# A change to a kernel

A Trainium2 kernel in raw Bass. Each change is traced through the code before it is run; then its result is given, and at the end why.

## The inputs

From the reference program:

~~~python
kernel_name = 'mk_adaln_d1_jaxref_r8_6c6236'
_drawn_inputs = setup_inputs
def setup_inputs(seed: int=0):
    np.random.seed(seed)
    _w = jnp.asarray
    def _L0_attn_setup():
        import jax, jax.numpy as jnp
        import numpy as np
        HEADS = 16
        DIM_HEAD = 64
        key = jax.random.key(seed)
        k1, k2, k3, k4 = jax.random.split(key, 4)
        B, T, D = (4, 128, 128)
        x = jax.random.normal(k1, (B, T, D), dtype=jnp.float32)
        w_qkv = jax.random.normal(k2, (3 * HEADS * DIM_HEAD, D), dtype=jnp.float32) * (1.0 / np.sqrt(D))
        w_out = jax.random.normal(k3, (D, HEADS * DIM_HEAD), dtype=jnp.float32) * (1.0 / np.sqrt(HEADS * DIM_HEAD))
        rel_bias = jax.random.normal(k4, (2 * 128 - 1, HEADS), dtype=jnp.float32) * 0.02
        return {'x': x, 'w_qkv': w_qkv, 'w_out': w_out, 'rel_bias': rel_bias}
    _L0_attn_in = _L0_attn_setup()
    def _L0_ffn_setup():
        import jax, jax.numpy as jnp
        import numpy as np
        BLOCK = 16
        _GRID = jnp.array([0.0, 0.5, 1.0, 1.5, 2.0, 3.0, 4.0, 6.0], dtype=jnp.float32)
        _MID = jnp.array([0.25, 0.75, 1.25, 1.75, 2.5, 3.5, 5.0], dtype=jnp.float32)
        def fp4_quant_dequant(x):
            shape = x.shape
            xb = x.reshape(shape[:-1] + (shape[-1] // BLOCK, BLOCK))
            scale = jnp.max(jnp.abs(xb), axis=-1, keepdims=True) / 6.0
            scale = jnp.maximum(scale, jnp.float32(1e-12))
            xn = xb / scale
            idx = jnp.searchsorted(_MID, jnp.abs(xn))
            q = _GRID[idx] * jnp.sign(xn) * scale
            return q.reshape(shape)
        def fp4_linear(x, w):
            xq = fp4_quant_dequant(x)
            wq = fp4_quant_dequant(w)
            return jnp.einsum('bsk,nk->bsn', xq, wq)
        key = jax.random.key(seed)
        k1, k2, k3, k4 = jax.random.split(key, 4)
        H, I = (128, 352)
        x = jax.random.normal(k1, (4, 512, H), dtype=jnp.float32)
        w_gate = jax.random.normal(k2, (I, H), dtype=jnp.float32) * 0.02
        w_up = jax.random.normal(k3, (I, H), dtype=jnp.float32) * 0.02
        w_down = jax.random.normal(k4, (H, I), dtype=jnp.float32) * 0.02
        return {'x': x, 'w_gate': w_gate, 'w_up': w_up, 'w_down': w_down}
    _L0_ffn_in = _L0_ffn_setup()
    _L0_c = _w((lambda *s: np.random.randn(*s).astype(np.float32) * 0.05)(4, 128))
    _L0_wmod = _w((lambda *s: np.random.randn(*s).astype(np.float32) * 0.05)(128, 6 * 128) * 128 ** (-0.5))
    _d = {'L0_attn_x': _L0_attn_in['x'], 'L0_attn_w_qkv': _L0_attn_in['w_qkv'], 'L0_attn_w_out': _L0_attn_in['w_out'], 'L0_attn_rel_bias': _L0_attn_in['rel_bias'], 'L0_ffn_w_gate': _L0_ffn_in['w_gate'], 'L0_ffn_w_up': _L0_ffn_in['w_up'], 'L0_ffn_w_down': _L0_ffn_in['w_down'], 'L0_c': _L0_c, 'L0_wmod': _L0_wmod}
    _x0 = _d['L0_attn_x']
    _d['L0_attn_x'] = jax.random.normal(jax.random.fold_in(jax.random.key(seed), 1), (4, 1024, 128), dtype=_x0.dtype)
    del _x0
    return _d
def setup_inputs(seed=0):
    import zlib
    import numpy as np
    out = dict(_drawn_inputs(seed))
    spreads = {}
    factors = {'L0_attn_rel_bias': 27.081, 'L0_ffn_w_gate': 8.0, 'L0_ffn_w_up': 8.0, 'L0_ffn_w_down': 8.0}
    for name, (base, spread) in spreads.items():
        noise = np.random.default_rng([zlib.crc32(name.encode()), seed]).standard_normal(out[name].shape)
        drawn = base * np.exp(spread * noise) if base else spread * noise
        out[name] = jnp.asarray(drawn.astype(out[name].dtype))
    for name, factor in factors.items():
        out[name] = (out[name] * factor).astype(out[name].dtype)
    return out
~~~

## The kernel

This version passes the check below. Parts that the changes do not touch are left out, as marked.

~~~python
from contextlib import ExitStack
import numpy as np
import concourse.bass as bass
from concourse import mybir
F32 = mybir.dt.float32
F32R = mybir.dt.float32r
U32 = mybir.dt.uint32
ALU = mybir.AluOpType
ACT = mybir.ActivationFunctionType
AX = mybir.AxisListType
P = 128
B, T, D = 4, 1024, 128
H, DH = 16, 64
I = 352
TILES = B * T // P
QT = T // P
# ... lines 17 to 20 left out
GROUPS = STEPS // GROUP
HALF = T // 2
N_BIAS = 255
CORNER = 2 * P
STRIP = CORNER + T
QSCALE = float(DH) ** -0.5
LN_EPS = 1e-5
BIG = 3.0e38
SCORE_RING = 4
EXP_LAG = 1
T_LAG = 2
PV_LAG = 6
PV_TILES = ((0, 1), (2, 3), (4, 5), (6, 7))
OT_LAG = PV_LAG + 4
# ... lines 35 to 41 stand in the diff
        BANK_USES[_s] = ("y", (_s - Y_LAG) // GROUP)
PROJECT = [BANK_USES[s] for s in sorted(BANK_USES) if BANK_USES[s][0] != "y"]
LAST_V = max(s for s in BANK_USES if BANK_USES[s][0] == "v")
Y_BEFORE = sum(1 for s in BANK_USES if BANK_USES[s][0] == "y" and BANK_USES[s][1] < 0)
BLOCK = 16
ROUND_SCALE = 0.75 * 2.0 ** 22
ROUND_BIAS = 1.125 * 2.0 ** 22
BELOW = 1.0 - 2.0 ** -23
EXPONENT = 0x7F800000
IC = -(-I // P)
REST = I - (IC - 1) * P
W_COLS = 2 * IC * D + I
def positive(count):
    return not isinstance(count, int) or count > 0
def uses_before(u, s):
    slots = [t for t in sorted(BANK_USES) if t < s]
    if isinstance(u, int) and u == 0:
        return len(PROJECT) + sum(1 for t in slots if BANK_USES[t][0] != "y" or BANK_USES[t][1] >= 0)
    base = len(BANK_USES) * u + (len(PROJECT) - Y_BEFORE)
    if isinstance(u, int) and u == UNITS - 1:
        inside = sum(1 for t in slots if BANK_USES[t][0] == "y")
        return base + inside + sum(1 for t in range(STEPS, s) if (t - Y_LAG) % GROUP == 0)
    return base + len(slots)
# ... lines 65 to 85 left out
def live(u, index):
    return index >= 0 or not (isinstance(u, int) and u == 0)
def ln2_batch(u, s, when):
    if isinstance(u, int):
        b, rest = divmod(STEPS * (u - LN2_UNIT) + s - when, STEPS)
        if rest == 0 and 0 <= b < B - 1:
            return b
    return None
def blocks(ap):
    return ap.rearrange("p (b k) -> p b k", k=BLOCK)
def wide(scale, n):
    return scale.unsqueeze(2).to_broadcast([P, n, BLOCK])
def prepare(nc, x_in, c_t, wmod, bias_t, corners, wqkv_t, w_gate, w_up, w_down, sb):
    with ExitStack() as ctx:
        def sbuf(name, shape, dt=F32):
            return ctx.enter_context(nc.sbuf_tensor(name, shape, dt))
        def sem(name):
            return ctx.enter_context(nc.semaphore(name))
# ... lines 104 to 109 left out
        stats = sbuf("stats", [P, TILES, 6])
        moments = sbuf("moments", [P, TILES, 2])
        rstd = sbuf("rstd", [P, 2, TILES])
# ... lines 113 to 122 left out
        x, hT, gates, ident, w_gu, w_dn = (sb[n] for n in ("x", "hT", "gates", "ident", "w_gu", "w_dn"))
# ... lines 124 to 136 left out
        root_ready = sem("root_ready")
# ... lines 138 to 140 left out
        dve_order = sem("dve_order")
# ... lines 142 to 324 left out
def attention(nc, wqkv_t, wout_t, corners, sb, ln2):
    with ExitStack() as ctx:
        def sbuf(name, shape, dt=F32):
            return ctx.enter_context(nc.sbuf_tensor(name, shape, dt))
        def sem(name):
            return ctx.enter_context(nc.semaphore(name))
        x, hT, gates, ident = sb["x"], sb["hT"], sb["gates"], sb["ident"]
# ... lines 332 to 360 left out
        bank_written = sem("bank_written")
        part_hi = sem("part_hi")
        h_copied = sem("h_copied")
# ... lines 364 to 378 left out
        dve_passed = sem("dve_passed")
        added = sem("added")
        with nc.Block() as block:
# ... lines 382 to 409 left out
            def _(pool):
# ... lines 411 to 418 left out
                def gate_wout(n):
# ... lines 420 to 427 left out
                    for a in range(2):
                        at = (n % 2) * 2 * D + a * D
# ... lines 430 to 432 left out
                def residual(n, j):
                    group = GROUPS * n + j
                    pool.wait_ge(y_scaled, group + 1)
                    if group > 0:
                        pool.wait_ge(added, group)
                    first = (n % B) * QT + (j % 2) * GROUP
                    tiles = x[:, first:first + GROUP, :].rearrange("p t d -> p (t d)")
                    nc.gpsimd.tensor_tensor(tiles, tiles, y_out[:, :], ALU.add).then_inc(added, 1)
                pool.sem_inc(w_in_place, 1)
                load_strip(0, 0)
                load_strip(0, 1)
                gate_wout(0)
                for n in range(UNITS):
                    hp, b = n // B, n % B
                    if n > 0:
                        if b == B - 1 and hp < PAIRS - 1:
# ... lines 449 to 460 stand in the diff
                        load_strip(hp + 1, 0)
                    residual(n, 0)
                    if b == B - 2 and hp < PAIRS - 1:
# ... lines 464 to 481 stand in the diff
                    what, half = use
                    cols = slice(half * HALF, (half + 1) * HALF)
                    act.wait_ge(bank_written, before + 1)
                    if what in ("q", "k"):
                        if use == ("q", 0) and not (isinstance(n, int) and n == 0):
                            act.wait_ge(qk_placed[0], 96 * n)
                            act.wait_ge(qk_placed[1], 96 * n)
                        part = 0 if what == "q" else 2
                        nc.scalar.activation(stage[:, part, cols], bank[:, :], ACT.Copy,
                                             scale=QSCALE if what == "q" else 1.0).then_inc(part_hi, 1)
                    else:
                        if half == 0 and not (isinstance(n, int) and n == 0):
                            act.wait_ge(v_placed[0], 16 * n)
                            act.wait_ge(v_placed[1], 16 * n)
                        nc.scalar.activation(
                            v_stage[:, :, 4 * half:4 * half + 4, 0:DH].rearrange("p a k d -> p k a d"),
                            bank[:, :].rearrange("p (k a d) -> p k a d", k=4, a=2),
                            ACT.Copy).then_inc(part_hi, 1)
                def slot(u, s):
# ... lines 501 to 505 left out
                    if i % GROUP == 0 and live(u, i) and i // GROUP < GROUPS:
# ... lines 507 to 510 left out
                        nc.scalar.activation(o_t[:, :], o_ps[:, :],
                                             ACT.Copy).then_inc(o_t_done, 1)
                    i = s - EXP_LAG
                    if live(u, i) and i < STEPS:
# ... lines 515 to 517 left out
                        nc.scalar.activation(scores[:, r, :], scores[:, r, :], ACT.Exp, scale=-1.0,
                                             bias=low[:, r:r + 1], accum_out=row_sum[:, i:i + 1]).then_inc(exped, 1)
# ... lines 520 to 550 left out
            def _(dve):
# ... lines 552 to 569 left out
                def slot(u, s):
                    g = STEPS * u + s
                    if s < STEPS:
# ... lines 573 to 578 left out
                        dve.sem_inc(dve_passed, 1)
                        first = min((QT - 1 - qt) * P, CORNER)
                        nc.vector.tensor_tensor_reduce(
                            out=scores[:, r, :], in0=s_ps[:, s % 2, :], in1=strip[a][:, first:first + T],
                            scale=-1.0, scalar=BIG, op0=ALU.add, op1=ALU.min,
                            accum_out=low[:, r:r + 1]).then_inc(biased, 1)
                    i = s - T_LAG
                    if live(u, i) and i < STEPS:
                        for h in range(2):
                            dve.wait_ge(p_hi_done, 2 * (g - T_LAG) + h + 1)
                            q = i % GROUP
                            at = ((i // GROUP) % 2, slice(4 * h, 4 * h + 4), slice(q * P, (q + 1) * P))
                            nc.vector.tensor_tensor(
                                p_lo[:, at[0], at[1], at[2]],
                                pt_ps[:, h, :].rearrange("p (k q) -> p k q", k=4),
                                p_hi[:, at[0], at[1], at[2]].bitcast(F32),
                                ALU.subtract).then_inc(p_lo_done, 1)
                    i = s - INV_LAG
                    if i % GROUP == 0 and live(u, i) and i // GROUP < GROUPS:
                        j = (i // GROUP) % GROUPS
                        if positive(GROUPS * u + i // GROUP - 1):
                            dve.wait_ge(y_scaled, GROUPS * u + i // GROUP - 1)
                        nc.vector.reciprocal(row_inv[:, j % 2, :],
                                             row_sum[:, j * GROUP:(j + 1) * GROUP]).then_inc(inverted, 1)
# ... lines 603 to 620 stand in the diff
            @block.tensor
            def _(pe):
                def bank_read(u, s):
                    unit, t = u, s - 1
                    while True:
                        if t < 0:
# ... lines 627 to 632 left out
                        if kind == "y":
                            return y_scaled, GROUPS * unit + index + 1
                        t -= 1
                def project(n, use):
                    what, half = use
                    if what == "v":
                        if half == 0:
                            pe.wait_ge(h_copied, 16 * n + 16)
# ... lines 641 to 651 left out
                def slot(u, s):
# ... lines 653 to 699 left out
                    if i % GROUP == 0 and live(u, i) and i // GROUP < GROUPS:
# ... lines 701 to 706 left out
                        ring = (unit % 2 if i >= 0 else (u + 1) % 2) * (2 * D)
# ... lines 708 to 711 left out
                        last.then_inc(bank_written, 1)
# ... lines 713 to 716 left out
                first = [s for s in sorted(BANK_USES) if BANK_USES[s][0] != "y"]
                for s in first:
                    if s != first[0]:
                        pe.wait_ge(*bank_read(-1, s))
                    project(0, BANK_USES[s])
                units(pe, slot, Y_LAG)
class SecondNorm:
    def __init__(self, nc, ctx, sb):
        def sbuf(name, shape):
            return ctx.enter_context(nc.sbuf_tensor(name, shape, F32))
        def sem(name):
            return ctx.enter_context(nc.semaphore(name))
        self.nc, self.x, self.gates = nc, sb["x"], sb["gates"]
        self.h = sb["hT"][:, :].rearrange("p (t d) -> p t d", d=D)
        self.stats = sbuf("stats2", [P, QT, 6])
        self.moment = sbuf("moments2", [P, B, QT, 2])
        self.rstd = sbuf("rstd2", [P, B, 2, QT])
# ... lines 734 to 744 stand in the diff
        self.exponent_ready = sem("ln2_exponent_ready")
        self.quantised = sem("ln2_quantised")
    def tiles(self, b):
# ... lines 748 to 803 stand in the diff
            dve.wait_ge(self.quantised, 2 * b + half)
        values = self.flat(b)[:, half * HALF:(half + 1) * HALF]
        self.nc.vector.tensor_scalar(self.exponent[:, :].bitcast(U32), values.bitcast(U32), EXPONENT, None,
                                     ALU.bitwise_and).then_inc(self.exponent_ready, 1)
    def quantise(self, pool, b, half):
        values = self.flat(b)[:, half * HALF:(half + 1) * HALF]
        scale = self.scale[:, 1, half * HALF // BLOCK:(half + 1) * HALF // BLOCK]
        pool.wait_ge(self.exponent_ready, 2 * b + half + 1)
        self.nc.gpsimd.tensor_scalar(self.exponent[:, :], self.exponent[:, :], ROUND_SCALE, ROUND_BIAS,
                                     ALU.mult, ALU.add).then_inc(self.round_order, 1)
        done = 3 * (2 * b + half)
        for k, op in ((1, ALU.add), (2, ALU.subtract)):
            pool.wait_ge(self.round_order, done + k)
            self.nc.gpsimd.tensor_tensor(values, values, self.exponent[:, :], op).then_inc(self.round_order, 1)
        pool.wait_ge(self.round_order, done + 3)
        self.nc.gpsimd.tensor_tensor(blocks(values), blocks(values), wide(scale, HALF // BLOCK),
                                     ALU.mult).then_inc(self.quantised, 1)
def ffn(nc, out, sb, ln2):
# ... lines 822 to 830 stand in the diff
        def sbuf(name, shape, dt=F32):
            return ctx.enter_context(nc.sbuf_tensor(name, shape, dt))
        def sem(name):
            return ctx.enter_context(nc.semaphore(name))
        h, w_gu = ln2.h, sb["w_gu"]
        w_dn = sbuf("w_dn_gated", [P, B * IC * D])
# ... lines 837 to 845 stand in the diff
            return ctx.enter_context(nc.psum_tensor(name, [P, banks, 512], F32))
# ... lines 847 to 852 stand in the diff
        gate_done = sem("gate_done")
        up_done = sem("up_done")
        silu_done = sem("silu_done")
        hid_done = sem("hid_done")
        tile_order = sem("tile_order")
        hid_split = sem("hid_split")
# ... lines 859 to 880 stand in the diff
                with sync.Fori(0, TILES // 4) as m:
                    sync.wait_ge(out_done, 2 * m + 2)
                    sync.dma_start(out[bass.ds(4 * m, 4)].rearrange("t p d -> p t d"),
                                   x[:, bass.ds(4 * m, 4), :]).then_inc(stored, 16)
                sync.wait_ge(stored, 16 * (TILES // 4))
            @block.gpsimd
            def _(pool):
                for b in range(B):
                    nc.gpsimd.tensor_tensor(
                        w_dn[:, b * IC * D:(b * IC + IC - 1) * D].rearrange("p (c d) -> p c d", d=D),
                        sb["w_dn"][:, 0:(IC - 1) * D].rearrange("p (c d) -> p c d", d=D),
                        gates[:, 3, b, :].unsqueeze(1).to_broadcast([P, IC - 1, D]), ALU.mult).then_inc(w_ready, 1)
                pool.wait_ge(w_ready, B)
                nc.gpsimd.tensor_tensor(
                    w_dn[0:REST, :].rearrange("p (b c d) -> p b c d", b=B, c=IC)[:, :, IC - 1, :],
# ... lines 896 to 991 stand in the diff
                        dve.wait_ge(tile_order, LINKS * n + 1)
# ... lines 993 to 1076 stand in the diff
def block_kernel(nc, x_in, wqkv_t, wout_t, bias_t, w_gate, w_up, w_down, c_t, wmod, out):
    with ExitStack() as ctx:
        sb = {
            "x": ctx.enter_context(nc.sbuf_tensor("x_sb", [P, TILES, D], F32)),
            "gates": ctx.enter_context(nc.sbuf_tensor("gates", [P, 4, B, D], F32)),
            "w_gu": ctx.enter_context(nc.sbuf_tensor("w_gu", [P, 2 * I], F32)),
            "w_dn": ctx.enter_context(nc.sbuf_tensor("w_dn", [P, IC * D], F32)),
            "ident": ctx.enter_context(nc.sbuf_tensor("ident", [P, P], F32)),
        }
        sb["hT"] = ctx.enter_context(nc.sbuf_tensor("hT", [P, B * T], F32))
        corners = nc.dram_tensor("corners", (H, P, CORNER), F32, kind="Internal").ap()
        ln2 = SecondNorm(nc, ctx, sb)
        with nc.sbuf_tensor("w_pair", [P, 3, P], F32) as w_pair:
# ... lines 1090 to 1113 left out
~~~

## The check

Each version is built for the chip and then run in the instruction-level simulator with its race detector on. The run must end, and the outputs must be finite and agree with the reference within bounds. A version can fail by a data race, a semaphore race, a deadlock, NaN or inf, wrong values, a read of memory that it has not written, or a refusal by the build. The simulator fills memory that was never written with NaN and refuses most reads of bytes that still belong to an earlier tile. The race detector takes semaphore waits and drains, with what follows from them, as order. Queue order serves between TensorE's matmuls and transposes, except in the row-tile case below; on another engine it does not order a compute instruction's write after an earlier compute instruction's read, whatever the distance. It also counts as data races, when nothing orders them, two engines on one PSUM bank and 32-partition quadrant, reads included; two matmuls from different row tiles of one tiling mode into one bank and quadrant; and two Pool instructions in which different Q7 cores both read or both write the same 16 partitions, the cores being counted from each operand's start partition. A wait on an engine's compute instruction covers its earlier compute instructions. Most reads of SBUF or PSUM bytes last written under another tensor's name are refused, padding included.

## Change 1, to the kernel above

~~~diff
--- before.py
+++ after.py
@@ -35,7 +35,8 @@
 INV_LAG = PV_LAG + 4
 Y_LAG = PV_LAG + 5
 LN2_UNIT = UNITS - B + 1
-LN2_MOMENTS, LN2_ROOT, LN2_INVERSE, LN2_SCALES, LN2_EXPONENTS = 9, 10, 12, 17, (21, 25)
+LN2_STATS, LN2_MOMENTS, LN2_ROOT, LN2_NORMALISE = (9, 10, 11, 12), 13, 14, (15, 16)
+LN2_LARGEST, LN2_SCALES, LN2_EXPONENTS = (20, 21), 22, (25, 28)
 BANK_USES = {4: ("q", 0), 5: ("q", 1), 6: ("k", 0), 8: ("k", 1), 10: ("v", 0), 12: ("v", 1)}
 for _s in range(STEPS):
     if (_s - Y_LAG) % GROUP == 0:
@@ -449,12 +450,10 @@
                             pool.wait_ge(w_loaded, 16 * (hp + 1))
                             pool.sem_inc(w_in_place, 1)
                         residual(n - 1, 2)
-                        if n > LN2_UNIT:
-                            ln2.divide(pool, n - LN2_UNIT - 1)
                         residual(n - 1, 3)
                         if n > LN2_UNIT:
+                            ln2.divide(nc.gpsimd, pool, n - LN2_UNIT - 1)
                             ln2.quantise(pool, n - LN2_UNIT - 1, 0)
-                            ln2.quantise(pool, n - LN2_UNIT - 1, 1)
                     if n < UNITS - 1:
                         gate_wout(n + 1)
                     if b == B - 1 and hp < PAIRS - 1:
@@ -464,18 +463,15 @@
                         pool.wait_ge(bank_written, uses_before(n, LAST_V) + 1)
                         nc.gpsimd.dma_start(w_pair[:, :, :],
                                             wqkv_t[:, :, (hp + 1) * P:(hp + 2) * P]).then_inc(w_loaded, 16)
+                    if n > LN2_UNIT:
+                        ln2.quantise(pool, n - LN2_UNIT - 1, 1)
+                    residual(n, 1)
                     if n >= LN2_UNIT:
-                        pool.wait_ge(bank_written, uses_before(n - 2, LAST_V) + 1)
-                        pool.wait_ge(h_copied, 16 * n)
-                        ln2.modulate(pool, n - LN2_UNIT)
-                    residual(n, 1)
+                        ln2.modulate(nc.gpsimd, pool, n - LN2_UNIT)
                     if b == B - 1 and hp < PAIRS - 1:
                         load_strip(hp + 1, 1)
                 residual(UNITS - 1, 2)
-                ln2.divide(pool, B - 2)
                 residual(UNITS - 1, 3)
-                ln2.quantise(pool, B - 2, 0)
-                ln2.quantise(pool, B - 2, 1)
             @block.scalar
             def _(act):
                 def project(n, use, before):
@@ -603,18 +599,29 @@
                     use = BANK_USES.get(s)
                     if use and use[0] != "y" and not (isinstance(u, int) and u == UNITS - 1):
                         project(u + 1, use, uses_before(u, s))
+                    for quarter in range(4):
+                        b = ln2_batch(u, s, LN2_STATS[quarter])
+                        if b is not None:
+                            dve.wait_ge(added, GROUPS * (LN2_UNIT + b))
+                            ln2.statistics(b, quarter)
                     b = ln2_batch(u, s, LN2_MOMENTS)
                     if b is not None:
-                        dve.wait_ge(added, GROUPS * (LN2_UNIT + b))
                         ln2.moments(dve, b)
-                    for when, step in ((LN2_INVERSE, ln2.inverse), (LN2_SCALES, ln2.scales)):
-                        b = ln2_batch(u, s, when)
+                    for half in range(2):
+                        b = ln2_batch(u, s, LN2_NORMALISE[half])
                         if b is not None:
-                            step(dve, b)
-                    for half in range(2):
+                            dve.wait_ge(bank_written, uses_before(LN2_UNIT - 2 + b, LAST_V) + 1)
+                            dve.wait_ge(h_copied, 16 * (LN2_UNIT + b))
+                            ln2.normalise(dve, b, half)
+                        b = ln2_batch(u, s, LN2_LARGEST[half])
+                        if b is not None:
+                            ln2.largest(dve, b, half)
                         b = ln2_batch(u, s, LN2_EXPONENTS[half])
                         if b is not None:
                             ln2.exponents(dve, b, half)
+                    b = ln2_batch(u, s, LN2_SCALES)
+                    if b is not None:
+                        ln2.scales(dve, b)
                 for k, use in enumerate(PROJECT):
                     project(0, use, k)
                 units(dve, slot, Y_LAG)
@@ -734,11 +741,12 @@
         self.exponent = sbuf("exponent2", [P, HALF])
         self.scale = sbuf("scale2", [P, 2, T // BLOCK])
         self.dve_order = sem("ln2_dve_order")
-        self.pool_order = sem("ln2_pool_order")
         self.round_order = sem("ln2_round_order")
         self.var_ready = sem("ln2_var_ready")
         self.root_ready = sem("ln2_root_ready")
         self.rstd_ready = sem("ln2_rstd_ready")
+        self.normalised = sem("ln2_normalised")
+        self.inverse_ready = sem("ln2_inverse_ready")
         self.modulated = sem("ln2_modulated")
         self.scales_ready = sem("ln2_scales_ready")
         self.divided = sem("ln2_divided")
@@ -748,56 +756,59 @@
         return slice(b * QT, (b + 1) * QT)
     def flat(self, b):
         return self.h[:, self.tiles(b), :].rearrange("p t d -> p (t d)")
+    def statistics(self, b, quarter):
+        for t in range(2 * quarter, 2 * quarter + 2):
+            self.nc.vector.bn_stats(self.stats[:, t, :], self.x[:, b * QT + t, :]).then_inc(self.dve_order, 1)
     def moments(self, dve, b):
-        for t in range(QT):
-            last = self.nc.vector.bn_stats(self.stats[:, t, :], self.x[:, b * QT + t, :])
-        last.then_inc(self.dve_order, 1)
-        dve.wait_ge(self.dve_order, 4 * b + 1)
+        dve.wait_ge(self.dve_order, (QT + 4) * b + QT)
         for t in range(QT):
             last = self.nc.vector.bn_aggr(self.moment[:, b, t, :], self.stats[:, t, :])
         last.then_inc(self.dve_order, 1)
-        dve.wait_ge(self.dve_order, 4 * b + 2)
+        dve.wait_ge(self.dve_order, (QT + 4) * b + QT + 1)
         self.nc.vector.tensor_scalar(self.rstd[:, b, 0, :], self.moment[:, b, :, 1], LN_EPS, None,
                                      ALU.add).then_inc(self.var_ready, 1)
     def root(self, act, b):
         act.wait_ge(self.var_ready, b + 1)
         self.nc.scalar.activation(self.rstd[:, b, 0, :], self.rstd[:, b, 0, :],
                                   ACT.Sqrt).then_inc(self.root_ready, 1)
-    def inverse(self, dve, b):
-        dve.wait_ge(self.root_ready, b + 1)
-        self.nc.vector.reciprocal(self.rstd[:, b, 1, :], self.rstd[:, b, 0, :]).then_inc(self.rstd_ready, 1)
-    def modulate(self, pool, b):
-        pool.wait_ge(self.rstd_ready, b + 1)
-        for t in range(QT):
-            last = self.nc.gpsimd.tensor_scalar(self.h[:, b * QT + t, :], self.x[:, b * QT + t, :],
+    def normalise(self, dve, b, half):
+        if half == 0:
+            dve.wait_ge(self.root_ready, b + 1)
+            self.nc.vector.reciprocal(self.rstd[:, b, 1, :], self.rstd[:, b, 0, :]).then_inc(self.rstd_ready, 1)
+            dve.wait_ge(self.rstd_ready, b + 1)
+        for t in range(half * QT // 2, (half + 1) * QT // 2):
+            last = self.nc.vector.tensor_scalar(self.h[:, b * QT + t, :], self.x[:, b * QT + t, :],
                                                 self.moment[:, b, t, 0:1], self.rstd[:, b, 1, t:t + 1],
                                                 ALU.subtract, ALU.mult)
-        last.then_inc(self.pool_order, 1)
-        pool.wait_ge(self.pool_order, 3 * b + 1)
+        last.then_inc(self.normalised, 1)
+    def modulate(self, engine, handle, b):
+        handle.wait_ge(self.normalised, 2 * b + 2)
         h = self.h[:, self.tiles(b), :]
-        for k, op, done in ((2, ALU.mult, self.pool_order), (1, ALU.add, self.modulated)):
-            self.nc.gpsimd.tensor_tensor(h, h, self.gates[:, k, b, :].unsqueeze(1).to_broadcast([P, QT, D]),
-                                         op).then_inc(done, 1)
+        for k, op in ((2, ALU.mult), (1, ALU.add)):
+            engine.tensor_tensor(h, h, self.gates[:, k, b, :].unsqueeze(1).to_broadcast([P, QT, D]),
+                                 op).then_inc(self.modulated, 1)
             if k == 2:
-                pool.wait_ge(self.pool_order, 3 * b + 2)
-    def scales(self, dve, b):
-        dve.wait_ge(self.modulated, b + 1)
+                handle.wait_ge(self.modulated, 2 * b + 1)
+    def largest(self, dve, b, half):
+        dve.wait_ge(self.modulated, 2 * b + 2)
         if b > 0:
             dve.wait_ge(self.quantised, 2 * b)
+        part = slice(half * HALF // BLOCK, (half + 1) * HALF // BLOCK)
+        self.nc.vector.tensor_reduce(self.scale[:, 0, part], blocks(self.flat(b)[:, half * HALF:(half + 1) * HALF]),
+                                     axis=AX.X, op=ALU.max, apply_absolute_value=True).then_inc(self.dve_order, 1)
+    def scales(self, dve, b):
         inverse, scale = self.scale[:, 0, :], self.scale[:, 1, :]
-        self.nc.vector.tensor_reduce(inverse, blocks(self.flat(b)), axis=AX.X, op=ALU.max,
-                                     apply_absolute_value=True).then_inc(self.dve_order, 1)
-        dve.wait_ge(self.dve_order, 4 * b + 3)
+        dve.wait_ge(self.dve_order, (QT + 4) * b + QT + 3)
         self.nc.vector.tensor_scalar(scale, inverse, 1.0 / 6.0, 1e-12, ALU.mult,
                                      ALU.max).then_inc(self.dve_order, 1)
-        dve.wait_ge(self.dve_order, 4 * b + 4)
-        self.nc.vector.reciprocal(inverse, scale).then_inc(self.scales_ready, 1)
-    def divide(self, pool, b):
-        pool.wait_ge(self.scales_ready, b + 1)
-        self.nc.gpsimd.tensor_scalar(self.flat(b), self.flat(b), BELOW, None, ALU.mult).then_inc(self.pool_order, 1)
-        pool.wait_ge(self.pool_order, 3 * b + 3)
-        self.nc.gpsimd.tensor_tensor(blocks(self.flat(b)), blocks(self.flat(b)),
-                                     wide(self.scale[:, 0, :], T // BLOCK), ALU.mult).then_inc(self.divided, 1)
+        dve.wait_ge(self.dve_order, (QT + 4) * b + QT + 4)
+        self.nc.vector.reciprocal(inverse, scale).then_inc(self.inverse_ready, 1)
+        dve.wait_ge(self.inverse_ready, b + 1)
+        self.nc.vector.tensor_scalar(inverse, inverse, BELOW, None, ALU.mult).then_inc(self.scales_ready, 1)
+    def divide(self, engine, handle, b):
+        handle.wait_ge(self.scales_ready, b + 1)
+        engine.tensor_tensor(blocks(self.flat(b)), blocks(self.flat(b)),
+                             wide(self.scale[:, 0, :], T // BLOCK), ALU.mult).then_inc(self.divided, 1)
     def exponents(self, dve, b, half):
         dve.wait_ge(self.divided, b + 1)
         if 2 * b + half > 0:
@@ -822,9 +833,13 @@
     x, gates, ident = sb["x"], sb["gates"], sb["ident"]
     HB = I // BLOCK
     PAIR = 2
-    UNIT = QT // PAIR
-    LAST = TILES // PAIR // UNIT - 1
-    GU_LAG, Q_LAG, H_LAG, DOWN_LAG = 1, 2, 3, 4
+    N_PAIRS = TILES // PAIR
+    UNIT = 2
+    FIRST, LAST = 3, N_PAIRS // UNIT - 1
+    RING = 4
+    PAIRS_OF_BATCH = QT // PAIR
+    LN2_REST = ((B - 2, 0, 1), (B - 2, 1, 2), (B - 1, 0, 4), (B - 1, 1, 5))
+    GU_LAG, ROUND_LAG, SCALE_LAG, H_LAG, DOWN_LAG = 1, 2, 3, 4, 4
     SCALED = I
     LINKS = 4
     with ExitStack() as ctx:
@@ -837,9 +852,9 @@
         hq = sbuf("hq", [P, 2, PAIR * D])
         hq_t = sbuf("hq_t", [P, 2, PAIR * P])
         silu = sbuf("silu", [P, 2, PAIR * I])
-        hid = sbuf("hid", [P, 2, PAIR * I])
-        hid_mag = sbuf("hid_mag", [P, 2, PAIR * I])
-        hid_scale = sbuf("hid_scale", [P, 2, 2, PAIR * HB])
+        hid = sbuf("hid", [P, RING, PAIR * I])
+        hid_mag = sbuf("hid_mag", [P, RING, PAIR * I])
+        hid_scale = sbuf("hid_scale", [P, RING, 2, PAIR * HB])
         hid_q = sbuf("hid_q", [P, 2, PAIR * I])
         hid_t = sbuf("hid_t", [P, 2, PAIR, IC, P])
         def psum(name, banks):
@@ -847,6 +862,8 @@
         hq_ps, gate_ps, up_ps, hid_ps, down_ps = (psum(n, b) for n, b in (
             ("hq_ps", 1), ("gate_ps", PAIR), ("up_ps", PAIR), ("hid_ps", PAIR), ("down_ps", 1)))
         w_ready = sem("w_ready")
+        pool_passed = sem("pool_passed")
+        dve_passed = sem("dve_passed2")
         hq_copied = sem("hq_copied")
         hq_turned = sem("hq_turned")
         hq_t_done = sem("hq_t_done")
@@ -859,22 +876,28 @@
         hid_rounding = sem("hid_rounding")
         hid_order = sem("hid_order")
         hid_q_done = sem("hid_q_done")
-        hid_half_scaled = sem("hid_half_scaled")
+        hid_part_scaled = sem("hid_part_scaled")
         hid_turned = sem("hid_turned")
         hid_t_done = sem("hid_t_done")
         down_done = sem("down_done")
         out_done = sem("out_done")
         stored = sem("stored")
+        def at(ring, n):
+            if len(ring.shape) == 3:
+                return ring[:, bass.ds(n % RING, 1), :].rearrange("p a k -> p (a k)")
+            return ring[:, bass.ds(n % RING, 1), :, :].rearrange("p a b k -> p (a b) k")
         def tile_units(engine, slot, drain):
-            for t in range(UNIT):
-                slot(0, t)
-            with engine.Fori(1, LAST) as u:
+            for j in range(UNIT * FIRST):
+                slot(j, j % UNIT)
+            with engine.Fori(FIRST, LAST) as u:
                 for t in range(UNIT):
-                    slot(u, t)
-            for t in range(UNIT + drain):
-                slot(LAST, t)
-        def exists(u, i):
-            return i < UNIT and live(u, i)
+                    slot(UNIT * u + t, t)
+            for j in range(UNIT * LAST, N_PAIRS + drain):
+                slot(j, j % UNIT)
+        def exists(n):
+            return not isinstance(n, int) or 0 <= n < N_PAIRS
+        def after(n, ring):
+            return not isinstance(n, int) or n >= ring
         with nc.Block() as block:
             @block.sync
             def _(sync):
@@ -896,96 +919,102 @@
                     sb["w_dn"][0:REST, (IC - 1) * D:IC * D].unsqueeze(1).to_broadcast([REST, B, D]),
                     gates[0:REST, 3, :, :], ALU.mult).then_inc(w_ready, 1)
                 pool.wait_ge(w_ready, B + 1)
-                ln2.modulate(pool, B - 1)
-                def slot(u, t):
-                    j = UNIT * u + t
-                    i = t - Q_LAG
-                    if exists(u, i):
-                        n = j - Q_LAG
-                        r = i % 2
+                ln2.divide(nc.gpsimd, pool, B - 2)
+                def slot(j, t):
+                    n = j - ROUND_LAG
+                    if exists(n):
                         pool.wait_ge(hid_rounding, n + 1)
-                        if live(u, i - 2):
-                            pool.wait_ge(hid_turned, n - 1)
-                        nc.gpsimd.tensor_tensor(hid[:, r, :], hid[:, r, :], hid_mag[:, r, :],
-                                                ALU.add).then_inc(hid_order, 1)
+                        pool.sem_inc(pool_passed, 1)
+                        nc.gpsimd.tensor_tensor(at(hid, n), at(hid, n), at(hid_mag, n), ALU.add).then_inc(hid_order, 1)
                         pool.wait_ge(hid_order, 2 * n + 1)
-                        nc.gpsimd.tensor_tensor(hid[:, r, :], hid[:, r, :], hid_mag[:, r, :],
+                        pool.sem_inc(pool_passed, 1)
+                        nc.gpsimd.tensor_tensor(at(hid, n), at(hid, n), at(hid_mag, n),
                                                 ALU.subtract).then_inc(hid_order, 1)
                         pool.wait_ge(hid_order, 2 * n + 2)
-                        nc.gpsimd.tensor_tensor(blocks(hid_q[:, r, SCALED:]), blocks(hid[:, r, SCALED:]),
-                                                wide(hid_scale[:, r, 1, SCALED // BLOCK:], (PAIR * I - SCALED) // BLOCK),
+                        if after(n, 2):
+                            pool.wait_ge(hid_turned, n - 1)
+                        pool.sem_inc(pool_passed, 1)
+                        nc.gpsimd.tensor_tensor(blocks(hid_q[:, t, SCALED:]), blocks(at(hid, n)[:, SCALED:]),
+                                                wide(at(hid_scale, n)[:, 1, SCALED // BLOCK:],
+                                                     (PAIR * I - SCALED) // BLOCK),
                                                 ALU.mult).then_inc(hid_q_done, 1)
-                    if isinstance(u, int) and u == 0 and t == 1:
-                        ln2.divide(pool, B - 1)
-                    if isinstance(u, int) and u == 0 and t >= 2:
-                        ln2.quantise(pool, B - 1, t - 2)
-                tile_units(pool, slot, DOWN_LAG)
+                    for b, half, when in LN2_REST:
+                        if isinstance(j, int) and j == when:
+                            ln2.quantise(pool, b, half)
+                tile_units(pool, slot, ROUND_LAG)
             @block.scalar
             def _(act):
                 ln2.root(act, B - 1)
-                def copy_tiles(u, t, ring):
-                    j = UNIT * u + t
-                    act.wait_ge(ln2.quantised, 2 * u + 2)
-                    if live(u, t - 2):
-                        act.wait_ge(hq_turned, j - 1)
-                    nc.scalar.activation(hq[:, ring, :].rearrange("p (a d) -> p a d", a=PAIR),
-                                         h[:, bass.ds(PAIR * j, PAIR), :], ACT.Copy).then_inc(hq_copied, 1)
-                copy_tiles(0, 0, 0)
-                def slot(u, t):
-                    j = UNIT * u + t
-                    if t < UNIT:
-                        act.wait_ge(hq_turned, j + 1)
-                        if live(u, t - 2):
-                            act.wait_ge(up_done, j - 1)
-                        nc.scalar.activation(hq_t[:, t % 2, :], hq_ps[:, 0, 0:PAIR * P], ACT.Copy).then_inc(hq_t_done, 1)
-                    i = t - GU_LAG
-                    if exists(u, i):
-                        n = j - GU_LAG
-                        act.wait_ge(gate_done, n + 1)
-                        if live(u, i - 2):
-                            act.wait_ge(hid_done, n - 1)
-                        nc.scalar.activation(silu[:, i % 2, :].rearrange("p (a k) -> p a k", a=PAIR),
-                                             gate_ps[:, :, 0:I], ACT.Silu).then_inc(silu_done, 1)
-                        act.wait_ge(hid_split, n + 1)
-                        nc.scalar.activation(hid_mag[:, i % 2, :], hid_mag[:, i % 2, :], ACT.Copy, scale=ROUND_SCALE,
-                                             bias=ROUND_BIAS).then_inc(hid_rounding, 1)
-                    i = t - H_LAG
-                    if exists(u, i):
-                        n = j - H_LAG
+                def copy_tiles(n, t):
+                    act.wait_ge(ln2.quantised, 2 * (n // PAIRS_OF_BATCH) + 2)
+                    if after(n, 2):
+                        act.wait_ge(hq_turned, n - 1)
+                    nc.scalar.activation(hq[:, t, :].rearrange("p (a d) -> p a d", a=PAIR),
+                                         h[:, bass.ds(PAIR * n, PAIR), :], ACT.Copy).then_inc(hq_copied, 1)
+                copy_tiles(0, 0)
+                def slot(j, t):
+                    n = j - H_LAG
+                    if exists(n):
                         act.wait_ge(hid_turned, n + 1)
-                        if live(u, i - 2):
+                        if after(n, 2):
                             act.wait_ge(down_done, n - 1)
                         nc.scalar.activation(
-                            hid_t[:, i % 2, :, 0:IC - 1, :],
+                            hid_t[:, t, :, 0:IC - 1, :],
                             hid_ps[:, :, 0:(IC - 1) * P].rearrange("p a (c q) -> p a c q", q=P), ACT.Copy)
-                        nc.scalar.activation(hid_t[0:REST, i % 2, :, IC - 1, :],
+                        nc.scalar.activation(hid_t[0:REST, t, :, IC - 1, :],
                                              hid_ps[0:REST, :, (IC - 1) * P:IC * P], ACT.Copy).then_inc(hid_t_done, 1)
-                    if t < UNIT - 1:
-                        copy_tiles(u, t + 1, (t + 1) % 2)
-                    elif t == UNIT - 1 and not (isinstance(u, int) and u == LAST):
-                        copy_tiles(u + 1, 0, 0)
+                    if exists(j):
+                        act.wait_ge(hq_turned, j + 1)
+                        if after(j, 2):
+                            act.wait_ge(up_done, j - 1)
+                        nc.scalar.activation(hq_t[:, t, :], hq_ps[:, 0, 0:PAIR * P], ACT.Copy).then_inc(hq_t_done, 1)
+                    if exists(j + 1):
+                        copy_tiles(j + 1, (t + 1) % 2)
+                    n = j - GU_LAG
+                    if exists(n):
+                        act.wait_ge(gate_done, n + 1)
+                        if after(n, 2):
+                            act.wait_ge(hid_done, n - 1)
+                        nc.scalar.activation(silu[:, (t + 1) % 2, :].rearrange("p (a k) -> p a k", a=PAIR),
+                                             gate_ps[:, :, 0:I], ACT.Silu).then_inc(silu_done, 1)
+                    n = j - ROUND_LAG
+                    if exists(n):
+                        act.wait_ge(hid_split, n + 1)
+                        nc.scalar.activation(at(hid_mag, n), at(hid_mag, n), ACT.Copy, scale=ROUND_SCALE,
+                                             bias=ROUND_BIAS).then_inc(hid_rounding, 1)
                 tile_units(act, slot, DOWN_LAG)
             @block.vector
             def _(dve):
+                for quarter in range(4):
+                    ln2.statistics(B - 1, quarter)
                 ln2.moments(dve, B - 1)
-                ln2.inverse(dve, B - 1)
-                def slot(u, t):
-                    j = UNIT * u + t
-                    i = t - GU_LAG
-                    if exists(u, i):
-                        n = j - GU_LAG
-                        r = i % 2
-                        inverse, scale = hid_scale[:, r, 0, :], hid_scale[:, r, 1, :]
-                        values = blocks(hid[:, r, :])
+                for half in range(2):
+                    ln2.normalise(dve, B - 1, half)
+                ln2.modulate(nc.vector, dve, B - 1)
+                def slot(j, t):
+                    n = j - GU_LAG
+                    if exists(n):
+                        inverse, scale = at(hid_scale, n)[:, 0, :], at(hid_scale, n)[:, 1, :]
+                        values = blocks(at(hid, n))
                         dve.wait_ge(silu_done, n + 1)
                         dve.wait_ge(up_done, n + 1)
-                        if live(u, i - 2):
-                            dve.wait_ge(hid_q_done, n - 1)
-                            dve.wait_ge(hid_half_scaled, n - 1)
+                        if after(n, RING - 1):
+                            dve.wait_ge(hid_q_done, n - 2)
+                            dve.wait_ge(hid_part_scaled, n - 2)
                         nc.vector.tensor_tensor(
-                            hid[:, r, :].rearrange("p (a k) -> p a k", a=PAIR),
-                            silu[:, r, :].rearrange("p (a k) -> p a k", a=PAIR), up_ps[:, :, 0:I],
+                            at(hid, n).rearrange("p (a k) -> p a k", a=PAIR),
+                            silu[:, (t + 1) % 2, :].rearrange("p (a k) -> p a k", a=PAIR), up_ps[:, :, 0:I],
                             ALU.mult).then_inc(hid_done, 1)
+                    n = j - SCALE_LAG
+                    if exists(n):
+                        dve.wait_ge(hid_order, 2 * n + 2)
+                        if after(n, 2):
+                            dve.wait_ge(hid_turned, n - 1)
+                        nc.vector.tensor_tensor(blocks(hid_q[:, (t + 1) % 2, 0:SCALED]), blocks(at(hid, n)[:, 0:SCALED]),
+                                                wide(at(hid_scale, n)[:, 1, 0:SCALED // BLOCK], SCALED // BLOCK),
+                                                ALU.mult).then_inc(hid_part_scaled, 1)
+                    n = j - GU_LAG
+                    if exists(n):
                         dve.wait_ge(hid_done, n + 1)
                         nc.vector.tensor_reduce(inverse, values, axis=AX.X, op=ALU.max,
                                                 apply_absolute_value=True).then_inc(tile_order, 1)
@@ -993,84 +1022,74 @@
                         nc.vector.tensor_scalar(scale, inverse, 1.0 / 6.0, 1e-12, ALU.mult,
                                                 ALU.max).then_inc(tile_order, 1)
                         dve.wait_ge(tile_order, LINKS * n + 2)
+                        dve.sem_inc(dve_passed, 1)
                         nc.vector.reciprocal(inverse, scale).then_inc(tile_order, 1)
                         dve.wait_ge(tile_order, LINKS * n + 3)
                         nc.vector.scalar_tensor_tensor(values, values, BELOW, wide(inverse, PAIR * HB),
                                                        ALU.mult, ALU.mult).then_inc(tile_order, 1)
                         dve.wait_ge(tile_order, LINKS * n + 4)
-                        nc.vector.tensor_scalar(hid_mag[:, r, :].bitcast(U32), hid[:, r, :].bitcast(U32),
+                        nc.vector.tensor_scalar(at(hid_mag, n).bitcast(U32), at(hid, n).bitcast(U32),
                                                 EXPONENT, None, ALU.bitwise_and).then_inc(hid_split, 1)
-                    i = t - Q_LAG
-                    if exists(u, i):
-                        n = j - Q_LAG
-                        r = i % 2
-                        dve.wait_ge(hid_order, 2 * n + 2)
-                        if live(u, i - 2):
-                            dve.wait_ge(hid_turned, n - 1)
-                        nc.vector.tensor_tensor(blocks(hid_q[:, r, 0:SCALED]), blocks(hid[:, r, 0:SCALED]),
-                                                wide(hid_scale[:, r, 1, 0:SCALED // BLOCK], SCALED // BLOCK),
-                                                ALU.mult).then_inc(hid_half_scaled, 1)
-                    if isinstance(u, int) and u == 0 and t == 1:
-                        ln2.scales(dve, B - 1)
-                    if isinstance(u, int) and u == 0 and t >= 2:
-                        ln2.exponents(dve, B - 1, t - 2)
-                    i = t - DOWN_LAG
-                    if exists(u, i):
-                        n = j - DOWN_LAG
+                    n = j - DOWN_LAG
+                    if exists(n):
                         dve.wait_ge(down_done, n + 1)
                         tiles = x[:, bass.ds(PAIR * n, PAIR), :].rearrange("p a d -> p (a d)")
                         nc.vector.tensor_tensor(tiles, down_ps[:, 0, 0:PAIR * D], tiles, ALU.add).then_inc(out_done, 1)
+                    if isinstance(j, int):
+                        for b, half, when in LN2_REST:
+                            if j == when - 1:
+                                if b == B - 1 and half == 0:
+                                    for part in range(2):
+                                        ln2.largest(dve, b, part)
+                                    ln2.scales(dve, b)
+                                    ln2.divide(nc.vector, dve, b)
+                                ln2.exponents(dve, b, half)
                 tile_units(dve, slot, DOWN_LAG)
             @block.tensor
             def _(pe):
                 pe.wait_ge(w_ready, B + 1)
-                def slot(u, t):
-                    j = UNIT * u + t
-                    if t < UNIT:
-                        pe.wait_ge(hq_copied, j + 1)
-                        if live(u, t - 1):
-                            pe.wait_ge(hq_t_done, j)
-                        for a in range(PAIR):
-                            last = nc.tensor.transpose(hq_ps[:, 0, a * P:(a + 1) * P],
-                                                       hq[:, t % 2, a * D:(a + 1) * D], ident[:, :])
-                        last.then_inc(hq_turned, 1)
-                    i = t - GU_LAG
-                    if exists(u, i):
-                        n = j - GU_LAG
-                        pe.wait_ge(hq_t_done, n + 1)
-                        if live(u, i - 1):
-                            pe.wait_ge(hid_done, n)
-                        for dst, first, ready in ((gate_ps, 0, gate_done), (up_ps, I, up_done)):
-                            for a in range(PAIR):
-                                last = nc.tensor.matmul(dst[:, a, 0:I], hq_t[:, i % 2, a * P:(a + 1) * P],
-                                                        w_gu[:, first:first + I], start=True, stop=True)
-                            last.then_inc(ready, 1)
-                    i = t - H_LAG
-                    if exists(u, i):
-                        n = j - H_LAG
+                def slot(j, t):
+                    n = j - H_LAG
+                    if exists(n):
                         pe.wait_ge(hid_q_done, n + 1)
-                        pe.wait_ge(hid_half_scaled, n + 1)
-                        if live(u, i - 1):
+                        pe.wait_ge(hid_part_scaled, n + 1)
+                        if after(n, 1):
                             pe.wait_ge(hid_t_done, n)
                         for a in range(PAIR):
                             for c in range(IC):
                                 rows = P if c < IC - 1 else REST
-                                at = a * I + c * P
+                                first = a * I + c * P
                                 last = nc.tensor.transpose(hid_ps[0:rows, a, c * P:(c + 1) * P],
-                                                           hid_q[:, i % 2, at:at + rows], ident[:, :])
+                                                           hid_q[:, t, first:first + rows], ident[:, :])
                         last.then_inc(hid_turned, 1)
-                    i = t - DOWN_LAG
-                    if exists(u, i):
-                        n = j - DOWN_LAG
-                        b = u if i >= 0 else u - 1
+                    if exists(j):
+                        pe.wait_ge(hq_copied, j + 1)
+                        if after(j, 1):
+                            pe.wait_ge(hq_t_done, j)
+                        for a in range(PAIR):
+                            last = nc.tensor.transpose(hq_ps[:, 0, a * P:(a + 1) * P],
+                                                       hq[:, t, a * D:(a + 1) * D], ident[:, :])
+                        last.then_inc(hq_turned, 1)
+                    n = j - GU_LAG
+                    if exists(n):
+                        pe.wait_ge(hq_t_done, n + 1)
+                        if after(n, 1):
+                            pe.wait_ge(hid_done, n)
+                        for dst, first, ready in ((gate_ps, 0, gate_done), (up_ps, I, up_done)):
+                            for a in range(PAIR):
+                                last = nc.tensor.matmul(dst[:, a, 0:I], hq_t[:, (t + 1) % 2, a * P:(a + 1) * P],
+                                                        w_gu[:, first:first + I], start=True, stop=True)
+                            last.then_inc(ready, 1)
+                    n = j - DOWN_LAG
+                    if exists(n):
                         pe.wait_ge(hid_t_done, n + 1)
-                        if live(u, i - 1):
+                        if after(n, 1):
                             pe.wait_ge(out_done, n)
                         for a in range(PAIR):
                             for c in range(IC):
                                 rows = P if c < IC - 1 else REST
-                                last = nc.tensor.matmul(down_ps[:, 0, a * D:(a + 1) * D], hid_t[0:rows, i % 2, a, c, :],
-                                                        w_dn[0:rows, bass.ds((b * IC + c) * D, D)],
+                                last = nc.tensor.matmul(down_ps[:, 0, a * D:(a + 1) * D], hid_t[0:rows, t, a, c, :],
+                                                        w_dn[0:rows, bass.ds((n // PAIRS_OF_BATCH * IC + c) * D, D)],
                                                         start=(c == 0), stop=(c == IC - 1))
                         last.then_inc(down_done, 1)
                 tile_units(pe, slot, DOWN_LAG)
~~~

### Trace

1. Hunks in order.
 - Constants: `LN2_STATS`, `LN2_MOMENTS` 13, `LN2_NORMALISE`, `LN2_LARGEST`; `LN2_SCALES` 17 to 22; `LN2_EXPONENTS` (21, 25) to (25, 28).
 - Attention Pool: divide and quantise move; the three calls for batch `B - 2` after the loop go; modulate follows `residual(n, 1)`.
 - Attention Vector: statistics in quarters, normalise (with the bank and `h_copied` waits), largest, scales.
 - `SecondNorm`: `pool_order` goes; `normalised` and `inverse_ready` come; `dve_order` steps by QT+4; `modulated` counts 2 per batch; BELOW moves onto the inverse.
 - `ffn`: a pair loop with `UNIT` 2, `RING` 4 for `hid`, `hid_mag` and `hid_scale`, `LN2_REST`, `pool_passed`, `dve_passed2`, and reordered slots on four engines.

2. Numbers. QT = 1024/128 = 8. `residual` runs j = 0..3 per unit, so GROUPS is 4, and with GROUP covering half of QT (4), STEPS is 16. Y_LAG = 6+5 = 11. UNITS is 8 pairs × 4 batches = 32, so LN2_UNIT = 29. `ln2_batch(u, s, when)` divides 16(u−29)+s−when by 16 and returns b when the remainder is 0 and 0 ≤ b < 3.

3. `dve_order`: statistics give 8 per batch, the last `bn_aggr` 1, largest 2, the scales `tensor_scalar` 1, in all 12 = QT+4. The waits at 12b+8, 12b+9, 12b+11 and 12b+12 match. Batch b's scales fall at s = 6 of the next unit, before batch b+1's statistics at s = 9, so the counts do not interleave. `stats` is rewritten after `dve.wait_ge(self.dve_order, (QT + 4) * b + QT + 1)`, which covers the reads by `bn_aggr`.

4. Is `h` overwritten too early by normalise, now on Vector? The two waits removed from Pool stand again ahead of `ln2.normalise`, with `LN2_UNIT - 2 + b` and `16 * (LN2_UNIT + b)`, the same numbers as n−2 and 16n. `modulate` waits `normalised` 2b+2, which the two halves supply. Its second op waits `modulated` 2b+1. `rstd` is ordered by `rstd_ready`. These agree.

5. `scale` between batches: `largest` writes row 0 after `quantised` ≥ 2b, when both halves of b−1 are done. `scales` writes row 1 behind that wait. The final in-place BELOW multiply waits `inverse_ready` b+1. Algebraically the factor merely moves; the rounding differs by at most about an ulp.

6. Pool at unit 31, run by hand: residual(30,2) and residual(30,3); divide(1) waits `scales_ready` 2, raised by Vector at s = 6; quantise(1,0) waits `exponent_ready` 3, raised at s = 9 (25−16); residual(31,0); quantise(1,1) waits 4, raised at s = 12; residual(31,1) needs the y of group 1 around s = 15; modulate(2) needs normalise at s = 15 and 16; then residual(31,2) and residual(31,3). Nothing Vector does up to s = 22 seems to wait on a later Pool entry. ScalarE's own lines for y are left out.

7. Which divides happen in attention? `if n > LN2_UNIT: ln2.divide(nc.gpsimd, pool, n - LN2_UNIT - 1)` with n = 30 and 31 gives batches 0 and 1. `divided` therefore ends attention at 2. Batch 2's divide is now in `ffn`: `ln2.divide(nc.gpsimd, pool, B - 2)`.

8. Does Vector in attention ask for batch 2's exponents? At u = 31, s = 25, `LN2_EXPONENTS[0]` = 25 gives 16·2+25−25 = 32, b = 2, remainder 0, and 2 < 3. So `ln2.exponents(dve, 2, 0)` is issued, if slot (31, 25) exists. The body of `units` is left out, but `units(dve, slot, Y_LAG)` with 16+11 = 27 steps suggests s up to 26.

9. The earlier code settles it. There `LN2_EXPONENTS` was (21, 25), and Pool in attention called `ln2.quantise(pool, B - 2, 1)`, which waits `exponent_ready` 6. The old `ffn` called exponents for B−1 only. The sixth increment could come only from `when` = 25 with b = 2, that is from this same slot. It ran then, so it runs now, with half 0 in place of half 1. `when` 28 needs s = 28, beyond the drain if that ends at 26.

10. The effect: `exponents` starts with `dve.wait_ge(self.divided, b + 1)`, here 3. The third increment is in the `ffn` block on Pool. Can Pool arrive there while Vector is still in attention? The old `ffn` Vector program began with `ln2.moments(dve, B - 1)`, reading `x` tiles that Pool's residual(31,3) had just added to, with no wait on `added`. The new one likewise begins with statistics. Since the earlier version passed the race detector, something orders that read after Pool's add, likely a join of all engines between the two blocks. The join itself is in lines left out or in the Block. Vector cannot reach it without `divided` 3, and Pool cannot pass it to raise `divided` to 3. The wait is never met.

11. Could the blocks not join after all? Then Pool would divide, the early exponents(2,0) would run, and `LN2_REST` entry (B−2, 0, 1) would issue exponents(2,0) again at j = 0: seven or more increments where six are counted, with the second write to `exponent` unordered against Pool's quantise(2,0). That would be a race, not a pass. The `LN2_REST` entry itself shows that the attention call was not intended.

12. `ffn` rings, briefly. Vector writes `hid` slot n%4 after `hid_q_done` and `hid_part_scaled` ≥ n−2, so pair n−3 is finished and slot n−4 free. `hid_mag` is read by Pool's add and subtract, before `hid_q_done`. `hid_q` slots have parity n%2: ROUND_LAG 2 gives t, SCALE_LAG 3 gives (t+1)%2, H_LAG 4 gives t; all agree. Overwriting waits `hid_turned` n−1. `hid_t` waits `down_done` n−1. No fault stands out here, and this code lies behind the blocked wait anyway.

13. Weighing: the attention slot (31, 25) waits for an increment placed after the join. It does not depend on schedule. Nothing earlier was found to race. The forecast is a hang on Vector's `divided` wait, with a race as the lesser possibility should the blocks not join.

Verdict before the run: it deadlocks (chance of passing: 5 in 100).

### Result

The version deadlocked.

~~~text
DeadlockException: Deadlock detected!
simulate(): machine quiescent with 5 timeline(s) still parked — deadlock:
  Core 0: SP waits for PL, PL waits for SP.
  The program has branches, so an instruction said to be still to come may never run.
  Core 0: SP is stuck at I-5284 (EventSemaphore): barrier_Pool_Activation_PE_DVE_SP_release (Sem97) is 0 and must be >= 1. PL I-5287 (EventSemaphore, just before kernel.py:912) would add 4, but comes 1 instruction after I-5286, where PL is stuck; 1 more instruction would add to it.
  Core 0: PL is stuck at I-5286 (EventSemaphore, just before kernel.py:912): barrier_Pool_Activation_PE_DVE_SP_gather (Sem96) is 3 and must be >= 4. SP I-6500 (Drain) would add 1, but comes 10 instructions after I-5284, where SP is stuck; 4 more instructions would add to it.
  Core 0: PE is stuck at I-5280 (EventSemaphore, just before kernel.py:1070): barrier_Pool_Activation_PE_DVE_SP_release (Sem97) is 0 and must be >= 1. PL I-5287 (EventSemaphore, just before kernel.py:912) would add 4, but comes 1 instruction after I-5286, where PL is stuck; 1 more instruction would add to it.
  Core 0: ACT is stuck at I-5278 (EventSemaphore, just before kernel.py:772): barrier_Pool_Activation_PE_DVE_SP_release (Sem97) is 0 and must be >= 1. PL I-5287 (EventSemaphore, just before kernel.py:912) would add 4, but comes 1 instruction after I-5286, where PL is stuck; 1 more instruction would add to it.
  ... the rest is left out
~~~

## Trying a fix

Steps 8 to 10 found it. In the message PL stands at `barrier_Pool_Activation_PE_DVE_SP_gather`, 3 where 4 is needed; SP, PE and ACT already await the release at 0. The missing arrival is DVE's; its own line is cut. Guarding the attention call keeps the schedule and `LN2_REST`.

~~~diff
--- before.py
+++ after.py
@@ -618,5 +618,5 @@
                             ln2.largest(dve, b, half)
                         b = ln2_batch(u, s, LN2_EXPONENTS[half])
-                        if b is not None:
+                        if b is not None and b < B - 2:
                             ln2.exponents(dve, b, half)
                     b = ln2_batch(u, s, LN2_SCALES)
~~~

Attention now asks only for the exponents of batches 0 and 1, whose divides Pool issues there, so DVE reaches the join. `exponent_ready` ends attention at 4, and `LN2_REST` supplies 5 to 8 in order, matching `quantise`. The remaining risk is the new `ffn` pair loop, which has not run yet: its ring waits and `divided`, raised by two engines, agree by hand, but a race in its reordered slots could still show. Chance of passing: 85 in 100.

The patched version passed the check.

The run confirms that Vector now gets past the join and that the `ffn` pair loop, which had not run before, meets the check; the patched version was not run on a chip. The guard cures the fault: batch 2's exponents stay in `ffn`, through `LN2_REST`. It adds no wait and gives up nothing of the change. The printed code shows no second place to mend.

## Why change 1 failed

The deciding rule, from code and message: a wait before an all-engine barrier cannot be met by an increment behind it. Before the change, `ln2.divide(pool, B - 2)` after `residual(UNITS - 1, 2)` in attention's Pool program met Vector's wait. A chip would hang too (not run); the Trainium skill's page "Debugging Trainium Hangs" names unsatisfiable semaphore waits as a cause.

The trace in hindsight. The forecast was right. Steps 7 to 10 decided it, and they hold.

Step 8 rested on the left-out body of `units`, and step 10 on a join inferred from the earlier pass. The message shows that barrier, with Pool stopped at it. This settles step 11's doubt: the blocks do join, so its race cannot arise. The pass of the patched version also bears out step 12's brief reading of the `ffn` rings, as far as the check reaches.

To carry over. When a producing step moves behind an all-engine barrier, list every wait on its semaphore ahead of the barrier, the pipeline's drain slots included, and work out for each batch whose step has moved which calls still fire there.
